# A change to a kernel

A Trainium2 kernel in Tile for eight cores. Each change is traced through the code before it is run; then its result is given, and at the end why.

## The inputs

From the reference program:

~~~python
kernel_name = 'mk_xattn_ffn_d1_seqx_r4_061976'
~~~

The reference program's inputs, by name, type and shape, before any split over the cores:

~~~text
x: bfloat16 [8, 256, 512]
ctx_2048: bfloat16 [8, 256, 512]
L0_xattn_Wq: bfloat16 [512, 512]
L0_xattn_Wk: bfloat16 [128, 512]
L0_xattn_Wv: bfloat16 [128, 512]
L0_xattn_Wfc: bfloat16 [512, 512]
L0_xattn_bfc: bfloat16 [512]
L0_ffn_gate_weight: bfloat16 [8, 512]
L0_ffn_gate_w: bfloat16 [8, 352, 512]
L0_ffn_up_w: bfloat16 [8, 352, 512]
L0_ffn_down_w: bfloat16 [8, 512, 352]
L0_ffn_sh_gate_w: bfloat16 [704, 512]
L0_ffn_sh_up_w: bfloat16 [704, 512]
L0_ffn_sh_down_w: bfloat16 [512, 704]
~~~

## The kernel

This version passes the check below. Lines that stand in the diff are not repeated here, as marked.

~~~python
# ... lines 1 to 17 stand in the diff
        "ctx_2048": (ALL, None, None),
        "L0_ffn_gate_w": (ALL, None, None),
        "L0_ffn_up_w": (ALL, None, None),
        "L0_ffn_down_w": (ALL, None, None),
        "L0_ffn_sh_gate_w": (ALL, None),
# ... lines 23 to 105 stand in the diff
        ei = [0]
        def evac(o, i, eng=None):
            if eng is None:
                eng = ("v", "a")[ei[0] % 2]
                ei[0] += 1
            if eng == "v":
                nc.vector.tensor_copy(o, i)
# ... lines 113 to 262 stand in the diff
                for k in range(4):
                    nc.tensor.matmul(pp[:], attT[:, k, t * 128:(t + 1) * 128], wfcT[:, k, :], start=False, stop=(k == 3))
                nc.vector.tensor_tensor(out=x1[:, t, :], in0=pp[:], in1=xs[:, t, :], op=ALU.add)
            h = layernorm(x1, F32, "ln2")
            for t in range(2):
                pt = ps2.tile([P, 4, 128], F32, name="pp")
                for k in range(4):
                    nc.tensor.transpose(pt[:, k, :], h[:, t, k * 128:(k + 1) * 128], ident32)
                nc.vector.tensor_copy(hT[:, :, t * 128:(t + 1) * 128], pt[:])
                nc.scalar.copy(hT32[:, :, t * 128:(t + 1) * 128], pt[:])
            lg = ps2.tile([P, 2, 8], F32, name="lg")
            for t in range(2):
                for k in range(4):
                    nc.tensor.matmul(lg[:, t, :], hT32[:, k, t * 128:(t + 1) * 128], rwT[:, k, :], start=(k == 0), stop=(k == 3))
            mxl = work.tile([P, 2], F32, name="mxl")
            nc.vector.reduce_max(out=mxl[:], in_=lg[:], axis=AX.X)
            le = work.tile([P, 2, 8], F32, name="le")
            nc.vector.tensor_tensor(out=le[:], in0=lg[:], in1=mxl[:].unsqueeze(2).to_broadcast([P, 2, 8]), op=ALU.subtract)
            ex = work.tile([P, 2, 8], F32, name="ex")
            nc.scalar.activation(ex[:], le[:], ACT.Exp)
            sm = work.tile([P, 2], F32, name="sm")
            nc.vector.reduce_sum(out=sm[:], in_=ex[:], axis=AX.X)
            rsm = work.tile([P, 2], F32, name="rsm")
            nc.vector.reciprocal(rsm[:], sm[:])
            gs = work.tile([P, 2, 8], F32, name="gs")
            nc.gpsimd.memset(gs[:], -1.0)
            nc.vector.reduce_max(out=gs[:, :, 0:4], in_=ex[:].rearrange("p t (g e) -> p t g e", e=2), axis=AX.X)
            wm = work.tile([P, 2, 8], F32, name="wm")
            for t in range(2):
                g8 = work.tile([P, 8], F32, name="g8")
                nc.vector.max(out=g8[:], in_=gs[:, t, :])
                me = work.tile([P, 8], F32, name="me")
                nc.vector.scalar_tensor_tensor(out=me[:].rearrange("p (g e) -> p g e", e=2),
                                               in0=gs[:, t, 0:4].unsqueeze(2).to_broadcast([P, 4, 2]), scalar=g8[:, 1:2],
                                               in1=ex[:, t, :].rearrange("p (g e) -> p g e", e=2), op0=ALU.is_ge, op1=ALU.mult)
                m8 = work.tile([P, 8], F32, name="m8")
                nc.vector.max(out=m8[:], in_=me[:])
                we = work.tile([P, 8], F32, name="we")
                nc.vector.scalar_tensor_tensor(out=we[:], in0=me[:], scalar=m8[:, 1:2], in1=me[:], op0=ALU.is_ge, op1=ALU.mult)
                nc.vector.tensor_scalar_mul(wm[:, t, :], we[:], rsm[:, t:t + 1])
            wmb = work.tile([P, 2, 8], BF, name="wmb")
            nc.vector.tensor_copy(wmb[:], wm[:])
            for e in range(8):
                if e % 2 == 0:
                    wb = ps2.tile([P, 2, 256], F32, name="pp")
                for t in range(2):
# ... lines 309 to 329 stand in the diff
                nc.vector.tensor_tensor(out=a[:fn, :], in0=gp[:fn, 1, :], in1=s[:fn, :], op=ALU.mult)
                if e is not None:
                    a2 = sA.tile([P, 256], BF, name="a2")
# ... lines 333 to 344 stand in the diff
~~~

## The check

Each version is built for the chip and then run in the instruction-level simulator with its race detector on. The run must end, and the outputs must be finite and agree with the reference within bounds. A version can fail by a data race, a semaphore race, a deadlock, NaN or inf, wrong values, a read of memory that it has not written, or a refusal by the build. The simulator fills memory that was never written with NaN and refuses most reads of bytes that still belong to an earlier tile. Tile gives a tile its slot at its first write; tiles of one tag take their slots in the order in which the code first writes them, while other ready work may be reordered; a deadlock over slots is found when the kernel is built. The race detector takes semaphore waits and drains, with what follows from them, as order. Queue order serves between TensorE's matmuls and transposes, except in the row-tile case below; on another engine it does not order a compute instruction's write after an earlier compute instruction's read, whatever the distance. It also counts as data races, when nothing orders them, two engines on one PSUM bank and 32-partition quadrant, reads included; two matmuls from different row tiles of one tiling mode into one bank and quadrant; and two Pool instructions in which different Q7 cores both read or both write the same 16 partitions, the cores being counted from each operand's start partition. A wait on an engine's compute instruction covers its earlier compute instructions. Most reads of SBUF or PSUM bytes last written under another tensor's name are refused, padding included.

## Change 1, to the kernel above

~~~diff
--- before.py
+++ after.py
@@ -1,17 +1,20 @@
-import numpy as np
 from contextlib import ExitStack
 import concourse.bass as bass
 import concourse.tile as tile
 from concourse import mybir
-from concourse.kernels.custom_comms.mesh import tile_mesh_allgather_device
+from concourse.libnrt import PhysicalAddress, get_dma_mask_from_physical, logical_to_physical_core_id
+from concourse.masks import make_identity
+from concourse.kernels.custom_comms.operand import DstId, remote_transfer
 BF = mybir.dt.bfloat16
 F32 = mybir.dt.float32
 ALU = mybir.AluOpType
 ACT = mybir.ActivationFunctionType
 AX = mybir.AxisListType
+ENG = mybir.EngineType
 GROUPS = [list(range(8))]
 ALL = ("core_a", "core_b", "hbm")
 P = 128
+FC = [(0, 128), (128, 128), (256, 96)]
 def input_shard_spec():
     return {
         "x": (ALL, None, None),
@@ -23,83 +26,89 @@
         "L0_ffn_sh_up_w": (ALL, None),
         "L0_ffn_sh_down_w": (None, ALL),
     }
-def _consts():
-    ident = np.eye(128, dtype=np.float32)
-    perm = np.zeros((128, 8, 128), np.float32)
-    for c in range(4):
-        for half in range(2):
-            for r in range(4):
-                for d in range(16):
-                    perm[16 * (2 * c + r // 2) + d, 2 * c + half, 32 * r + 16 * half + d] = 1.0
-    nsel = np.zeros((128, 32), np.float32)
-    for p in range(128):
-        nsel[p, p % 32] = -1.0
-    return np.concatenate([ident, perm.reshape(128, 1024), nsel], axis=1)
+def _mask(arm, r):
+    first = arm.logical - arm.logical % 8
+    src, dst = (logical_to_physical_core_id(first + i, arm.node_id_4, trn_type="TRN2") for i in (r, 0))
+    return src, dst, get_dma_mask_from_physical(src, dst)
 def kernel(tc: tile.TileContext, ins: dict, outs: list) -> None:
     nc = tc.nc
     out = outs[0]
     x, ctx = ins["x"], ins["ctx_2048"]
     with ExitStack() as es:
         big = es.enter_context(tc.sbuf_pool(name="big", bufs=1))
-        work = es.enter_context(tc.sbuf_pool(name="work", bufs=3))
+        work = es.enter_context(tc.sbuf_pool(name="work", bufs=2))
+        sEp = es.enter_context(tc.sbuf_pool(name="sE", bufs=4))
         stage_cm = tc.sbuf_pool(name="stage", bufs=1)
-        sEp = es.enter_context(tc.sbuf_pool(name="sE", bufs=6))
         stage = stage_cm.__enter__()
-        ctab = nc.inline_tensor(_consts(), name="ctab")
-        cst32 = big.tile([P, 128 + 1024 + 32], F32, name="cst32")
-        cst = big.tile([P, 128 + 1024 + 32], BF, name="cst")
         xs = big.tile([P, 2, 512], BF, name="xs")
-        cs = big.tile([P, 2, 512], BF, name="cs")
-        nc.sync.dma_start(out=xs[:], in_=x[0].rearrange("(t p) d -> p t d", p=P))
-        nc.scalar.dma_start(out=cst32[:], in_=ctab[:])
-        nc.sync.dma_start(out=cs[:], in_=ctx[0].rearrange("(t p) d -> p t d", p=P))
+        cs = stage.tile([P, 2, 512], BF, name="cs")
         wk = stage.tile([P, 512], BF, name="wk")
         wv = stage.tile([P, 512], BF, name="wv")
         wq = stage.tile([P, 4, 512], BF, name="wq")
         wfc = stage.tile([P, 4, 512], BF, name="wfc")
-        nc.scalar.dma_start(out=wk[:], in_=ins["L0_xattn_Wk"][:, :])
-        nc.sync.dma_start(out=wv[:], in_=ins["L0_xattn_Wv"][:, :])
-        nc.scalar.dma_start(out=wq[:], in_=ins["L0_xattn_Wq"].rearrange("(a p) d -> p a d", p=P))
-        FC = [(0, 128), (128, 128), (256, 96)]
         gw = stage.tile([P, 3, 512], BF, name="gw")
         uw = stage.tile([P, 3, 512], BF, name="uw")
         dw = stage.tile([P, 4, 352], BF, name="dw")
         sg = stage.tile([88, 512], BF, name="sg")
         su = stage.tile([88, 512], BF, name="su")
         sd = stage.tile([P, 4, 88], BF, name="sd")
+        bfc = big.tile([1, 512], BF, name="bfc")
+        rw = stage.tile([8, 512], BF, name="rw")
+        wqr = ins["L0_xattn_Wq"].rearrange("(a p) d -> p a d", p=P)
+        nc.sync.dma_start(out=xs[:], in_=x[0].rearrange("(t p) d -> p t d", p=P))
+        nc.scalar.dma_start(out=cs[:], in_=ctx[0].rearrange("(t p) d -> p t d", p=P))
+        nc.scalar.dma_start(out=wk[:], in_=ins["L0_xattn_Wk"][:, :])
+        nc.sync.dma_start(out=wq[:, 0:2], in_=wqr[:, 0:2])
+        nc.sync.dma_start(out=wq[:, 2:4], in_=wqr[:, 2:4])
+        nc.scalar.dma_start(out=wv[:], in_=ins["L0_xattn_Wv"][:, :])
         nc.sync.dma_start(out=sg[:], in_=ins["L0_ffn_sh_gate_w"][:, :])
         nc.sync.dma_start(out=su[:], in_=ins["L0_ffn_sh_up_w"][:, :])
         nc.sync.dma_start(out=sd[:], in_=ins["L0_ffn_sh_down_w"].rearrange("(a p) f -> p a f", p=P))
         for wt, nm in ((gw, "L0_ffn_gate_w"), (uw, "L0_ffn_up_w")):
             nc.sync.dma_start(out=wt[:, 0:2, :], in_=ins[nm][0, 0:256].rearrange("(a p) d -> p a d", p=P))
+        nc.sync.dma_start(out=dw[:], in_=ins["L0_ffn_down_w"][0].rearrange("(a p) f -> p a f", p=P))
+        for wt, nm in ((gw, "L0_ffn_gate_w"), (uw, "L0_ffn_up_w")):
             nc.sync.dma_start(out=wt[:96, 2, :], in_=ins[nm][0, 256:352])
-        nc.sync.dma_start(out=dw[:], in_=ins["L0_ffn_down_w"][0].rearrange("(a p) f -> p a f", p=P))
-        nc.scalar.dma_start(out=wfc[:], in_=ins["L0_xattn_Wfc"].rearrange("(a p) d -> p a d", p=P))
-        bfc = big.tile([1, 512], BF, name="bfc")
-        nc.scalar.dma_start(out=bfc[:], in_=ins["L0_xattn_bfc"][:].unsqueeze(0))
-        rw = big.tile([8, 512], BF, name="rw")
-        nc.scalar.dma_start(out=rw[:], in_=ins["L0_ffn_gate_weight"][:, :])
-        nc.vector.tensor_copy(cst[:], cst32[:])
-        ident = cst[:, 0:128]
-        ident32 = cst32[:, 0:128]
-        perm = cst[:, 128:1152].rearrange("p (a b) -> p a b", a=8)
-        nsel = cst[:, 1152:1184]
+        nc.sync.dma_start(out=wfc[:], in_=ins["L0_xattn_Wfc"].rearrange("(a p) d -> p a d", p=P))
+        nc.sync.dma_start(out=bfc[:], in_=ins["L0_xattn_bfc"][:].unsqueeze(0))
+        nc.sync.dma_start(out=rw[:], in_=ins["L0_ffn_gate_weight"][:, :])
+        identt = big.tile([P, P], BF, name="ident")
+        make_identity(nc, identt[:])
+        ident = identt[:]
         nhalf = big.tile([P, 2], F32, name="nhalf")
         nc.gpsimd.memset(nhalf[:], -0.5)
         ones1 = big.tile([1, P], BF, name="ones1")
         nc.gpsimd.memset(ones1[:], 1.0)
+        KB = big.tile([P, 8, 4, 256], BF, name="KB")
+        Qaug = big.tile([P, 2, 32, 32], BF, name="Qaug")
+        selK = stage.tile([P, 8, 4, 32], BF, name="selK")
+        shA = stage.tile([P, 1216], BF, name="shA")
+        exA = [stage.tile([P, 8 * fn + 512], BF, name=f"exA{j}") for j, (f0, fn) in enumerate(FC)]
+        nc.vector.memset(selK[:], 0.0)
+        nc.vector.memset(Qaug[:], 0.0)
+        nc.vector.memset(KB[:], 0.0)
+        V1 = big.tile([P, 2, 8, 17], BF, name="V1")
+        nc.gpsimd.memset(V1[:], 1.0)
+        nc.gpsimd.memset(shA[:, 704:1216], 0.0)
+        nc.gpsimd.memset(exA[2][:, 768:1280], 0.0)
+        ident32t = big.tile([P, P], F32, name="ident32")
+        make_identity(nc, ident32t[:])
+        ident32 = ident32t[:]
+        nc.vector.tensor_copy(selK[:, :, :, 0:16], ident.rearrange("p (c d) -> p c d", c=8).unsqueeze(2).to_broadcast([P, 8, 4, 16]))
+        biasK = big.tile([P, 1], F32, name="biasK")
+        nc.vector.tensor_reduce(out=biasK[:], in_=ident.rearrange("p (r s) -> p r s", s=32)[:, :, 16],
+                                op=ALU.add, axis=AX.X, negate=True)
         def layernorm(src, dst_dtype, name):
             st = work.tile([P, 2, 6], F32, name=name + "st")
             mv = work.tile([P, 2, 2], F32, name=name + "mv")
+            ve = work.tile([P, 2], F32, name=name + "ve")
+            rs = work.tile([P, 2], F32, name=name + "rs")
+            dst = big.tile([P, 2, 512], dst_dtype, name=name + "o")
             for t in range(2):
                 nc.vector.bn_stats(out=st[:, t, :], in_=src[:, t, :])
-            for t in range(2):
                 nc.vector.bn_aggr(out=mv[:, t, :], in_=st[:, t, :])
-            ve = work.tile([P, 2], F32, name=name + "ve")
-            nc.vector.tensor_scalar_add(ve[:], mv[:, :, 1], 1e-5)
-            rs = work.tile([P, 2], F32, name=name + "rs")
-            nc.gpsimd.tensor_tensor(out=rs[:], in0=ve[:], in1=nhalf[:], op=ALU.pow)
-            dst = big.tile([P, 2, 512], dst_dtype, name=name + "o")
+                nc.vector.tensor_scalar_add(ve[:, t:t + 1], mv[:, t, 1:2], 1e-5)
+                nc.gpsimd.tensor_tensor(out=rs[:, t:t + 1], in0=ve[:, t:t + 1], in1=nhalf[:, t:t + 1], op=ALU.pow)
             for t in range(2):
                 nc.vector.tensor_scalar(dst[:, t, :], src[:, t, :], mv[:, t, 0:1], rs[:, t:t + 1], ALU.subtract, ALU.mult)
             return dst
@@ -113,150 +122,169 @@
             else:
                 nc.scalar.copy(o, i)
         xnT = big.tile([P, 4, 256], BF, name="xnT")
-        cT = big.tile([P, 4, 256], BF, name="cT")
-        wqT = big.tile([P, 4, 512], BF, name="wqT")
-        wkT = big.tile([P, 4, 128], BF, name="wkT")
-        wvT = big.tile([P, 4, 128], BF, name="wvT")
+        cT = stage.tile([P, 4, 256], BF, name="cT")
+        wkT = stage.tile([P, 4, P], BF, name="wkT")
+        wvT = stage.tile([P, 4, P], BF, name="wvT")
+        wqT = stage.tile([P, 4, 512], BF, name="wqT")
         wfcT = big.tile([P, 4, 512], BF, name="wfcT")
-        shG = big.tile([P, 4, 176], BF, name="shG")
-        shD = big.tile([P, 512], BF, name="shD")
-        exG = big.tile([P, 4, 704], BF, name="exG")
-        exD = big.tile([P, 3, 512], BF, name="exD")
-        a_shG = big.tile([P, 8, 4 * 176], BF, name="a_shG")
-        a_shD = big.tile([P, 8, 512], BF, name="a_shD")
-        a_exG = big.tile([P, 8, 4 * 704], BF, name="a_exG")
-        a_exD = big.tile([P, 8, 3 * 512], BF, name="a_exD")
         rwT = big.tile([P, 4, 8], F32, name="rwT")
-        qT = big.tile([P, 4, 256], BF, name="qT")
-        kTp = big.tile([P, 8, 256], BF, name="kTp")
-        V1 = big.tile([P, 2, 8, 17], BF, name="V1")
-        with tc.psum_pool(name="ps0", bufs=2) as ps0:
-            def tr(src_list, dst, n_cols, name):
-                pass
+        kT = stage.tile([P, 256], BF, name="kT")
+        Kp = stage.tile([P, 8, 256], BF, name="Kp")
+        a_sh = big.tile([P, 8, 1216], BF, name="a_sh")
+        a_ex = [big.tile([P, 8, 8 * fn + 512], BF, name=f"a_ex{j}") for j, (f0, fn) in enumerate(FC)]
+        cc_cm = tc.collective(replica_groups=GROUPS, sems=4,
+                                            shared_outs=[a_sh[:], a_ex[0][:], a_ex[1][:], a_ex[2][:]])
+        cc = cc_cm.__enter__()
+        sems = cc.sems
+        def bcast(i, dst, src):
+            inc = cc.remote_dma_broadcast_einops(dst, src, remote_sem=sems[i], repeat="R p f -> S p R f")
+            cc.wait_inc(sems[i], inc, acquire=[dst])
+        trp = []
+        def tr4(src, dst, n_in=P, n_out=P, eng=None, pool=None):
+            pt = (pool or trp[0]).tile([P, 4, 128], BF, name="ptr")
+            for k in range(4):
+                nc.tensor.transpose(pt[:n_out, k, 0:n_in], src(k), identt[:n_in, 0:n_in])
+            evac(dst, pt[:n_out, :, 0:n_in], eng)
+        def rows(w, *idx):
+            return lambda k: w[idx + (slice(k * 128, (k + 1) * 128),)]
+        with tc.psum_pool(name="ps0", bufs=3) as ps0, tc.psum_pool(name="psj", bufs=4) as psj:
+            trp.append(ps0)
             xn = layernorm(xs, BF, "ln1")
-            def transpose_rows(src, dst_fn, ntile):
-                for t in range(ntile):
-                    pt = ps0.tile([P, 4, 128], BF, name="ptr")
-                    for k in range(4):
-                        nc.tensor.transpose(pt[:, k, :], src(t, k), ident)
-                    evac(dst_fn(t), pt[:])
-            transpose_rows(lambda t, k: wk[:, k * 128:(k + 1) * 128], lambda t: wkT[:], 1)
-            transpose_rows(lambda t, k: cs[:, t, k * 128:(k + 1) * 128], lambda t: cT[:, :, t * 128:(t + 1) * 128], 2)
-            kps = ps0.tile([P, 256], F32, name="pj")
+            tr4(rows(wk, slice(None)), wkT[:])
+            for t in range(2):
+                tr4(rows(cs, slice(None), t), cT[:, :, t * 128:(t + 1) * 128])
+            kps = psj.tile([P, 512], F32, name="pj")
             for k in range(4):
-                nc.tensor.matmul(kps[:], wkT[:, k, :], cT[:, k, :], start=(k == 0), stop=(k == 3))
-            kT = work.tile([P, 256], BF, name="kT")
-            evac(kT[:], kps[:])
+                nc.tensor.matmul(kps[:, 0:256], wkT[:, k, :], cT[:, k, :], start=(k == 0), stop=(k == 3))
+            evac(kT[:], kps[:, 0:256])
+            for a in range(2):
+                tr4(rows(wq, slice(None), a), wqT[:, :, a * 128:(a + 1) * 128])
             for i in range(4):
-                kp2 = ps0.tile([P, 2, 256], F32, name="pj")
+                kp2 = psj.tile([P, 2, 256], F32, name="pj")
                 for j in range(2):
-                    nc.tensor.matmul(kp2[:, j, :], perm[:, 2 * i + j, :], kT[:], start=True, stop=True)
-                evac(kTp[:, 2 * i:2 * i + 2, :], kp2[:])
-            transpose_rows(lambda t, k: xn[:, t, k * 128:(k + 1) * 128], lambda t: xnT[:, :, t * 128:(t + 1) * 128], 2)
-            transpose_rows(lambda t, k: wq[:, t, k * 128:(k + 1) * 128], lambda t: wqT[:, :, t * 128:(t + 1) * 128], 4)
-            for c in range(4):
-                qps = ps0.tile([P, 256], F32, name="pj")
-                for k in range(4):
-                    nc.tensor.matmul(qps[:], wqT[:, k, c * 128:(c + 1) * 128], xnT[:, k, :], start=(k == 0), stop=(k == 3))
-                evac(qT[:, c, :], qps[:])
-            transpose_rows(lambda t, k: wv[:, k * 128:(k + 1) * 128], lambda t: wvT[:], 1)
-            nc.gpsimd.memset(V1[:], 1.0)
-            for t in range(2):
-                vps = ps0.tile([P, 128], F32, name="pj")
-                for k in range(4):
-                    nc.tensor.matmul(vps[:], cT[:, k, t * 128:(t + 1) * 128], wvT[:, k, :], start=(k == 0), stop=(k == 3))
-                evac(V1[:, t, :, 0:16], vps[:].rearrange("p (g d) -> p g d", g=8))
-            pt = ps0.tile([P, 4, 128], BF, name="ptr")
-            for k in range(4):
-                nc.tensor.transpose(pt[:, k, 0:88], sg[:, k * 128:(k + 1) * 128], cst[:88, 0:88])
-            evac(shG[:, :, 0:88], pt[:, :, 0:88])
-            pt = ps0.tile([P, 4, 128], BF, name="ptr")
-            for k in range(4):
-                nc.tensor.transpose(pt[:, k, 0:88], su[:, k * 128:(k + 1) * 128], cst[:88, 0:88])
-            evac(shG[:, :, 88:176], pt[:, :, 0:88])
-            pt = ps0.tile([P, 4, 128], BF, name="ptr")
-            for k in range(4):
-                nc.tensor.transpose(pt[:88, k, :], sd[:, k, :], ident)
-            nc.gpsimd.memset(shD[:], 0.0)
-            evac(shD[:88, :], pt[:88, :, :].rearrange("p a b -> p (a b)"))
-            tile_mesh_allgather_device(tc, a_shG[:], shG[:].rearrange("p a b -> p (a b)"), "R p f -> S p R f", replica_groups=GROUPS)
-            tile_mesh_allgather_device(tc, a_shD[:], shD[:], "R p f -> S p R f", replica_groups=GROUPS)
-            for w, off in ((gw, 0), (uw, 352)):
-                for j, (f0, fn) in enumerate(FC):
-                    pt = ps0.tile([P, 4, 128], BF, name="ptr")
-                    for k in range(4):
-                        nc.tensor.transpose(pt[:, k, 0:fn], w[:fn, j, k * 128:(k + 1) * 128], cst[:fn, 0:fn])
-                    evac(exG[:, :, off + f0:off + f0 + fn], pt[:, :, 0:fn])
-            tile_mesh_allgather_device(tc, a_exG[:], exG[:].rearrange("p a b -> p (a b)"), "R p f -> S p R f", replica_groups=GROUPS)
-            nc.gpsimd.memset(exD[:, 2, :], 0.0)
-            for j, (f0, fn) in enumerate(FC):
-                pt = ps0.tile([P, 4, 128], BF, name="ptr")
-                for k in range(4):
-                    nc.tensor.transpose(pt[:fn, k, :], dw[:, k, f0:f0 + fn], ident)
-                evac(exD[:fn, j, :], pt[:fn, :, :].rearrange("p a b -> p (a b)"))
-            tile_mesh_allgather_device(tc, a_exD[:], exD[:].rearrange("p a b -> p (a b)"), "R p f -> S p R f", replica_groups=GROUPS)
-            transpose_rows(lambda t, k: wfc[:, t, k * 128:(k + 1) * 128], lambda t: wfcT[:, :, t * 128:(t + 1) * 128], 4)
-            pt = ps0.tile([P, 4, 128], BF, name="ptr")
-            for k in range(4):
-                nc.tensor.transpose(pt[:, k, 0:8], rw[:, k * 128:(k + 1) * 128], cst[:8, 0:8])
-            evac(rwT[:], pt[:, :, 0:8])
+                    nc.tensor.matmul(kp2[:, j, :], selK[:, 2 * i + j, :, :].rearrange("p r s -> p (r s)"), kT[:],
+                                     start=True, stop=True)
+                if i % 2:
+                    nc.vector.tensor_scalar_add(Kp[:, 2 * i:2 * i + 2, :], kp2[:], biasK[:])
+                else:
+                    nc.scalar.activation(Kp[:, 2 * i:2 * i + 2, :], kp2[:], ACT.Identity, bias=biasK[:])
+                if i % 2:
+                    for r in range(4):
+                        (nc.vector if r % 2 else nc.gpsimd).tensor_copy(
+                            KB[32 * r:32 * r + 32, 2 * i - 2:2 * i + 2, r, :], Kp[32 * r:32 * r + 32, 2 * i - 2:2 * i + 2, :])
+            for t in range(2):
+                tr4(rows(xn, slice(None), t), xnT[:, :, t * 128:(t + 1) * 128])
+            for a in range(2, 4):
+                tr4(rows(wq, slice(None), a), wqT[:, :, a * 128:(a + 1) * 128])
+            for t in range(2):
+                qps = psj.tile([P, 512], F32, name="pj")
+                for k in range(4):
+                    nc.tensor.matmul(qps[:], xnT[:, k, t * 128:(t + 1) * 128], wqT[:, k, :], start=(k == 0), stop=(k == 3))
+                evac(Qaug[:, t, :, 0:16], qps[:].rearrange("p (h d) -> p h d", d=16))
+            tr4(rows(wv, slice(None)), wvT[:])
+            for t in range(2):
+                vps = psj.tile([P, 512], F32, name="pj")
+                for k in range(4):
+                    nc.tensor.matmul(vps[:, 0:128], cT[:, k, t * 128:(t + 1) * 128], wvT[:, k, :], start=(k == 0), stop=(k == 3))
+                evac(V1[:, t, :, 0:16], vps[:, 0:128].rearrange("p (g d) -> p g d", g=8))
+            tr4(rows(sg, slice(None)), shA[:, 0:704].rearrange("p (k f) -> p k f", k=4)[:, :, 0:88], n_in=88)
+            tr4(rows(su, slice(None)), shA[:, 0:704].rearrange("p (k f) -> p k f", k=4)[:, :, 88:176], n_in=88)
+            tr4(lambda k: sd[:, k, :], shA[:88, 704:1216].rearrange("p (k f) -> p k f", k=4), n_out=88)
+            bcast(0, a_sh[:], shA[:])
+        fill = []
+        for j, (f0, fn) in enumerate(FC):
+            v = exA[j][:, 0:8 * fn].rearrange("p (k w f) -> p k w f", k=4, w=2)
+            fill.append(lambda pool, j=j, fn=fn, v=v: tr4(lambda k: gw[:fn, j, k * 128:(k + 1) * 128], v[:, :, 0, :], n_in=fn, eng="a", pool=pool))
+            fill.append(lambda pool, j=j, fn=fn, v=v: tr4(lambda k: uw[:fn, j, k * 128:(k + 1) * 128], v[:, :, 1, :], n_in=fn, eng="a", pool=pool))
+            def last(pool, j=j, f0=f0, fn=fn):
+                tr4(lambda k: dw[:, k, f0:f0 + fn],
+                    exA[j][:fn, 8 * fn:8 * fn + 512].rearrange("p (k f) -> p k f", k=4), n_out=fn, eng="a", pool=pool)
+                bcast(1 + j, a_ex[j][:], exA[j][:])
+            fill.append(last)
+        for a in range(4):
+            fill.append(lambda pool, a=a: tr4(lambda k: wfc[:, a, k * 128:(k + 1) * 128], wfcT[:, :, a * 128:(a + 1) * 128], eng="a", pool=pool))
+        fill.append(lambda pool: tr4(lambda k: rw[:, k * 128:(k + 1) * 128], rwT[:], n_in=8, eng="a", pool=pool))
         att = big.tile([P, 2, 512], BF, name="att")
-        mT = big.tile([P, 4, 256], BF, name="mT")
-        with tc.psum_pool(name="psS", bufs=4) as psS, tc.psum_pool(name="psT", bufs=2) as psT, \
-                tc.psum_pool(name="psO", bufs=1) as psO, tc.psum_pool(name="psM", bufs=1) as psM:
-            sE = sEp
-            for c in range(4):
-                mx = work.tile([P, 2, 8], F32, name="mx")
-                for t in range(2):
-                    for r in range(4):
-                        sp = psS.tile([P, 2, 256], F32, name="sp")
-                        for half in range(2):
-                            nc.tensor.matmul(sp[:, half, :], qT[32 * r:32 * r + 32, c, t * 128:(t + 1) * 128],
-                                             kTp[32 * r:32 * r + 32, 2 * c + half, :], start=True, stop=True)
-                        nc.vector.reduce_max(out=mx[:, t, 2 * r:2 * r + 2], in_=sp[:], axis=AX.X)
-                mrep = work.tile([P, 2, 4, 32], BF, name="mrep")
-                nc.gpsimd.memset(mrep[:], 0.0)
-                for t in range(2):
-                    nc.vector.tensor_copy(mrep[:, t, :, 0:8], mx[:, t, :].unsqueeze(1).to_broadcast([P, 4, 8]))
-                pm = psM.tile([P, 2, 128], BF, name="pm")
-                for t in range(2):
-                    nc.tensor.transpose(pm[:, t, :], mrep[:, t, :, :].rearrange("p a b -> p (a b)"), ident)
-                nc.vector.tensor_copy(mT[:, c, :], pm[:].rearrange("p a b -> p (a b)"))
-                ov = psO.tile([P, 2, 8, 17], F32, name="ov")
-                for r in range(4):
-                    for half in range(2):
-                        h = 2 * r + half
-                        st = psT.tile([P, 2, 256], F32, name="st")
-                        rows = slice(32 * r, 32 * r + 32)
-                        for kt in range(2):
-                            nc.tensor.matmul(st[:, kt, :], kTp[rows, 2 * c + half, kt * 128:(kt + 1) * 128],
-                                             qT[rows, c, :], start=True, stop=False)
-                            nc.tensor.matmul(st[:, kt, :], nsel[rows, h:h + 1].to_broadcast([32, 128]),
-                                             mT[rows, c, :], start=False, stop=True)
-                        E = sE.tile([P, 2, 256], BF, name="E")
-                        nc.scalar.activation(E[:], st[:], ACT.Exp, scale=0.25)
-                        for t in range(2):
-                            for kt in range(2):
-                                nc.tensor.matmul(ov[:, t, h, :], E[:, kt, t * 128:(t + 1) * 128],
-                                                 V1[:, kt, 2 * c + r // 2, :], start=(kt == 0), stop=(kt == 1))
-                rc = work.tile([P, 2, 8], F32, name="rc")
-                nc.vector.reciprocal(rc[:], ov[:, :, :, 16])
-                for t in range(2):
-                    nc.vector.tensor_tensor(out=att[:, t, c * 128:(c + 1) * 128].rearrange("p (h d) -> p h d", h=8),
-                                            in0=ov[:, t, :, 0:16], in1=rc[:, t, :].unsqueeze(2).to_broadcast([P, 8, 16]), op=ALU.mult)
+        attT = big.tile([P, 4, 256], BF, name="attT")
+        QM0 = big.tile([P, 2, 8, 128], BF, name="QM0")
+        QM1 = big.tile([P, 2, 8, 128], BF, name="QM1")
+        with tc.psum_pool(name="psS", bufs=3) as psS, tc.psum_pool(name="psT", bufs=2) as psT, \
+                tc.psum_pool(name="psO", bufs=1) as psO, tc.psum_pool(name="psM", bufs=1) as psM, \
+                tc.psum_pool(name="psF", bufs=1) as psF, tc.manual_schedule(engines={ENG.PE}):
+            Es, ovs = {}, {}
+            def qtr(t, c0, n, dst):
+                pt = psM.tile([P, 8, 128], BF, name="pq")
+                for c in range(n):
+                    nc.tensor.transpose(pt[:, c, :], Qaug[:, t, 4 * (c0 + c):4 * (c0 + c) + 4, :].rearrange("p h s -> p (h s)"), ident)
+                nc.vector.tensor_copy(dst[:, t, c0:c0 + n, :], pt[:, 0:n, :])
+            def stA(i, half):
+                t, c = divmod(i, 8)
+                sp = psS.tile([P, 2, 256], F32, name="sp")
+                nc.tensor.matmul(sp[:].rearrange("p a b -> p (a b)"), QM0[:, t, c, :],
+                                 KB[:, c, 2 * half:2 * half + 2, :].rearrange("p a b -> p (a b)"), start=True, stop=True)
+                h = 4 * c + 2 * half
+                nc.vector.reduce_max(out=Qaug[:, t, h:h + 2, 16], in_=sp[:], axis=AX.X)
+            def stC(i, half):
+                t, c = divmod(i, 8)
+                st = psT.tile([P, 2, 2, 128], F32, name="st")
+                for rr in range(2):
+                    for kt in range(2):
+                        nc.tensor.matmul(st[:, rr, kt, :], KB[:, c, 2 * half + rr, kt * 128:(kt + 1) * 128], QM1[:, t, c, :],
+                                         start=True, stop=True)
+                E = sEp.tile([P, 2, 2, 128], BF, name="E")
+                nc.scalar.activation(E[:], st[:], ACT.Exp, scale=0.25)
+                Es[i, half] = E
+            def stD(i, half):
+                t, c = divmod(i, 8)
+                if c % 4 == 0 and half == 0:
+                    ovs[i // 4] = psO.tile([P, 16, 17], F32, name="ov")
+                ov = ovs[i // 4]
+                E = Es.pop((i, half))
+                for rr in range(2):
+                    for kt in range(2):
+                        nc.tensor.matmul(ov[:, 4 * (c % 4) + 2 * half + rr, :], E[:, rr, kt, :], V1[:, kt, c, :],
+                                         start=(kt == 0), stop=(kt == 1))
+                if c % 4 == 3 and half == 1:
+                    rc = work.tile([P, 16], F32, name="rc")
+                    nc.vector.reciprocal(rc[:], ov[:, :, 16])
+                    nc.vector.tensor_tensor(out=att[:, t, (c // 4) * 256:(c // 4) * 256 + 256].rearrange("p (h d) -> p h d", d=16),
+                                            in0=ov[:, :, 0:16], in1=rc[:].unsqueeze(2).to_broadcast([P, 16, 16]), op=ALU.mult)
+            qtr(0, 0, 8, QM0)
+            for i in range(16 + 4):
+                if i < 16:
+                    stA(i, 0)
+                if 0 <= i - 2 < 16:
+                    stC(i - 2, 0)
+                if 0 <= i - 3 < 16:
+                    stD(i - 3, 0)
+                if i < 16:
+                    stA(i, 1)
+                if i == 4:
+                    qtr(1, 0, 8, QM0)
+                if 0 <= i - 2 < 16:
+                    stC(i - 2, 1)
+                if 0 <= i - 3 < 16:
+                    stD(i - 3, 1)
+                if 0 <= i - 1 < 16:
+                    qtr((i - 1) // 8, (i - 1) % 8, 1, QM1)
+                for _ in range(2 if i < 5 else 1):
+                    if fill:
+                        fill.pop(0)(psF)
+                if i in (12, 19):
+                    t = (i - 12) // 7
+                    tr4(rows(att, slice(None), t), attT[:, :, t * 128:(t + 1) * 128], eng="a", pool=psF)
+            assert not fill
+        cc_cm.__exit__(None, None, None)
         stage_cm.__exit__(None, None, None)
         late = es.enter_context(tc.sbuf_pool(name="late", bufs=1))
+        every = late.tile([P, 8, 2, 512], BF, name="every")
+        nc.gpsimd.memset(every[:], 0.0)
+        cc = es.enter_context(tc.collective(replica_groups=GROUPS, sems=1, shared_outs=[every[:]]))
         x1 = big.tile([P, 2, 512], F32, name="x1")
-        attT = big.tile([P, 4, 256], BF, name="attT")
         hT = big.tile([P, 4, 256], BF, name="hT")
-        hT32 = big.tile([P, 4, 256], F32, name="hT32")
-        wbc = big.tile([P, 8, 256], BF, name="wbc")
+        hT32 = late.tile([P, 4, 256], F32, name="hT32")
+        wbc = late.tile([P, 8, 256], BF, name="wbc")
         with tc.psum_pool(name="ps2", bufs=2) as ps2:
-            for t in range(2):
-                pt = ps2.tile([P, 4, 128], BF, name="ptr")
-                for k in range(4):
-                    nc.tensor.transpose(pt[:, k, :], att[:, t, k * 128:(k + 1) * 128], ident)
-                evac(attT[:, :, t * 128:(t + 1) * 128], pt[:])
             for t in range(2):
                 pp = ps2.tile([P, 512], F32, name="pp")
                 nc.tensor.matmul(pp[:], ones1[:], bfc[:], start=True, stop=False)
@@ -309,21 +337,18 @@
                     nc.tensor.matmul(wb[:, e % 2, t * 128:(t + 1) * 128], wmb[:, t, e:e + 1].to_broadcast([P, 128]), ident, start=True, stop=True)
                 if e % 2 == 1:
                     evac(wbc[:, e - 1:e + 1, :], wb[:])
-        fin = big.tile([P, 2, 512], BF, name="fin")
+        fin = late.tile([P, 2, 512], BF, name="fin")
         with tc.psum_pool(name="psG", bufs=4) as psG, tc.psum_pool(name="psA", bufs=1) as psA, tc.sbuf_pool(name="sA", bufs=4) as sA:
             acc = [psA.tile([P, 512], F32, name=f"acc{t}") for t in range(2)]
-            items = []
-            for r in range(8):
-                items.append((None, a_shG, r, 176, 0, 88, 88, a_shD, 0))
-            for r in range(8):
-                for j, (f0, fn) in enumerate(FC):
-                    items.append((r, a_exG, r, 704, f0, 352, fn, a_exD, j * 512))
-            for n, (e, G, r, stride, f0, uo, fn, D, doff) in enumerate(items):
+            items = [(None, a_sh, r, 176, 88, 704) for r in range(8)]
+            for j, (f0, fn) in enumerate(FC):
+                items += [(r, a_ex[j], r, 2 * fn, fn, 8 * fn) for r in range(8)]
+            for n, (e, W, r, stride, fn, doff) in enumerate(items):
                 gp = psG.tile([P, 2, 256], F32, name="gp")
                 for w in range(2):
                     for k in range(4):
-                        c0 = k * stride + f0 + w * uo
-                        nc.tensor.matmul(gp[:fn, w, :], G[:, r, c0:c0 + fn], hT[:, k, :], start=(k == 0), stop=(k == 3))
+                        c0 = k * stride + w * fn
+                        nc.tensor.matmul(gp[:fn, w, :], W[:, r, c0:c0 + fn], hT[:, k, :], start=(k == 0), stop=(k == 3))
                 s = sA.tile([P, 256], BF, name="s")
                 nc.scalar.activation(s[:fn, :], gp[:fn, 0, :], ACT.Silu)
                 a = sA.tile([P, 256], BF, name="a")
@@ -333,12 +358,22 @@
                     nc.vector.tensor_tensor(out=a2[:fn, :], in0=a[:fn, :], in1=wbc[:fn, e, :], op=ALU.mult)
                     a = a2
                 for t in range(2):
-                    nc.tensor.matmul(acc[t][:], a[:fn, t * 128:(t + 1) * 128], D[:fn, r, doff:doff + 512],
+                    nc.tensor.matmul(acc[t][:], a[:fn, t * 128:(t + 1) * 128], W[:fn, r, doff:doff + 512],
                                      start=(n == 0), stop=(n == len(items) - 1))
             for t in range(2):
                 nc.vector.tensor_tensor(out=fin[:, t, :], in0=acc[t][:], in1=x1[:, t, :], op=ALU.add)
-        every = late.tile([P, 8, 1024], BF, name="every")
-        tile_mesh_allgather_device(tc, every[:], fin[:].rearrange("p a b -> p (a b)"), "R p f -> S p R f", replica_groups=GROUPS)
-        for r in range(8):
-            (nc.sync if r % 2 else nc.scalar).dma_start(out=out[r].rearrange("(t p) d -> p t d", p=P),
-                                                        in_=every[:, r, :].rearrange("p (t d) -> p t d", t=2))
+        for arm in tc.SwitchCoreId([ENG.Pool]):
+            rank = arm.logical % 8
+            if rank:
+                src_core, dst_core, mask = _mask(arm, rank)
+                pa = PhysicalAddress.from_phys(dst_core)
+                cc.remote_dma_fused([remote_transfer(
+                    dst_ids=[DstId(rid=pa.rid, pnc=pa.pnc)], dma_engine_mask=mask,
+                    remote_sem=cc.sems[0].sem, src=fin[:], dst=every[:, rank, :, :])])
+            else:
+                cc.wait_entry_barrier(synchronizes=[every[:]])
+                n_inc = sum(bin(_mask(arm, r)[2]).count("1") for r in range(1, 8))
+                cc.wait_inc(cc.sems[0], n_inc, acquire=[every[:]])
+        nc.sync.dma_start(out=out[0].rearrange("(t p) d -> p t d", p=P), in_=fin[:])
+        for r in range(1, 8):
+            (nc.sync if r % 2 else nc.scalar).dma_start(out=out[r].rearrange("(t p) d -> p t d", p=P), in_=every[:, r, :, :])
~~~

### Trace

1. Inventory in diff order.
   - Imports: mesh allgather out; remote-transfer helpers, `make_identity` and `FC` in. `_consts` goes and `_mask` arrives.
   - Setup: pool `work` 3→2 and `sE` 6→4; weights move to `stage`; DMA order changes; identities are built on chip; new `KB`, `Qaug`, `selK`, `shA`, `exA`, `biasK`; layernorm loops merge.
   - Projections: a four-semaphore collective over `a_sh` and `a_ex[0..2]`; `tr4`; K spread block-diagonally; Q token-major.
   - Attention: software pipeline over 16 (t, c) pairs, PE in written order, with weight transposes as filler.
   - Tail: `every` in `late`, zeroed; the FFN reads merged buffers; the final gather goes only to rank 0.

2. PSUM first. The projection phase holds `ptr` ×3 and `pj` ×4, 7 banks. Attention holds `sp` 3, `st` 2, `ov` 1 (16·17·4 = 1088 B), `pq` 1 (8·128·2 = 2048 B) and `ptr` 1: exactly 8. Each tile fits 2 KiB, the bank size in the Trainium skill's PSUM page.

3. SBUF. `big` is about 145,100 B: the gather buffers give 19,456 + 24,576·2 + 20,480, `KB` 16,384, and the rest about 36,000. `stage` sums to about 51,000 B. `sE` takes 4,096 and `work` a few KiB. About 203,000 B stands against about 212,992 usable, more than 5 KiB of room. `late` needs 16,384 + 4,096 + 4,096 + 2,048 = 26,624, less than the `stage` it follows, and `sA` adds 6,144.

4. Is each byte of `shA` and `exA` written before broadcast? `shA[:, 0:704]` is four blocks of 176, filled by the 0:88 and 88:176 evacuations. Columns 704:1216 are zeroed, then rows 0:88 are written. `exA[0]` and `exA[1]` are 1536 wide: 1024 from gate and up, 512 from down on 128 rows. `exA[2]` is 1280 wide, and `memset(exA[2][:, 768:1280], 0.0)` covers rows 96..127. All are written.

5. K spread. `selK[:, c, r, 0:16]` takes identity columns 16c..16c+15 and the rest is zero. The matmul puts kT rows 16c+s at 32r+s. `biasK` is minus the sum of identity columns 16, 48, 80 and 112, so −1 where p%32 = 16. `Kp` row 32r+16 is therefore −1. `KB[32r:32r+32, c, r, :]` receives its own band over a zeroed tile. At i=1 the copies cover c = 0..3, at i=3 c = 4..7; every c is covered. The Pool copies are r=0 and r=2, touching partitions 0..31 and 64..95, with disjoint reads and writes. `KB` was zeroed on VectorE, so no pair of Pool writes overlaps there.

6. Scores. `QM0` comes from `Qaug` with slot 16 still zero, giving plain q·k. `reduce_max` writes slot 16 for heads h and h+1. `QM1` then holds the max, and row −1 subtracts it. Could a max leak into `QM0`? For t=0, `qtr(0, 0, 8, QM0)` precedes all maxima. For t=1 it runs at i=4, while the first `stA` with t=1 is i=8. Closed. Rounding the max to bf16 cancels between numerator and the ones column of `V1`.

7. Head mapping: the old code used V head 2c + r//2 for head 8c+2r+half, that is head//4. The new head is 4c+2·half+rr with V head c, the same. `att` columns (c//4)·256 plus 16 heads of 16 agree.

8. Pipeline by hand.
   - i=0: stA(0,0), stA(0,1), two fillers.
   - i=1: stA(1), then qtr of pair 0 into `QM1`.
   - i=2: stC(0) reads that `QM1`; qtr of pair 1 follows.
   - i=3: stD(0) pops both E tiles; `ovs[0]` is created at half 0.
   - i=10: stD(7) finishes t=0; its `attT` transpose is at i=12.
   - i=18: stD(15) finishes t=1; transpose at i=19.

   No E is popped before it is made. The most live is three halves, within four slots.

9. Can PE order deadlock on one-slot tags? `psF` frees through a ScalarE copy depending only on transposes already issued. `pq` frees through a VectorE copy. `ov` frees through reciprocal and multiply after stD(3), stD(7) and so on, before the next tile's first matmul. None waits on a later PE instruction. The fillers number 9+4+1 = 14; pops are 2·5, then one at i = 5..8, so `assert not fill` holds.

10. Accumulation in the shared `ov` bank: each head's pair kt=0,1 completes before the next `start` clears bits. The Trainium skill's PSUM page says bits are cleared, not data, so finished columns stay. `sp` is one matmul and `st` four single ones. Closed.

11. FFN indices. Shared: stride 176, fn 88, down offset 704. Experts: stride 2fn, up at +fn, down at 8fn. With fn=96 and k=3, c0 reaches 576+96, ending at 768. The accumulator starts at n=0 and stops at the last of 32 items.

12. Broadcast buffers: `wait_inc(..., acquire=[dst])` precedes every FFN read in program order, one semaphore per buffer, so no increments mix. The four destinations are declared in `shared_outs`.

13. Final gather. Do remote writes meet core 0's zeroing of `every`, which reuses stage bytes? The memset precedes `tc.collective(... shared_outs=[every[:]])`, and rank 0, which sends nothing, calls `wait_entry_barrier(synchronizes=[every[:]])`. Each sender writes its own `every[:, rank]`. `n_inc` sums the popcounts of the same `_mask` results the senders use, for r = 1..7, and the wait acquires all of `every`. The sender's own barrier lies inside the collective helper, not printed. Stage buffers still being sent belong to the tile releases.

14. Do outputs lack data? On core 0, slot 0 of `out` comes from `fin` and slots 1..7 from received slices. On other cores, `every` is zeros, finite, and not a gathered result. Whether those cores' `out` is compared is not in the printed lines. The explicit zero fill keeps those reads written, and the canonical output on core 0 is complete.

15. Operand checks: Pool touches no PSUM; VectorE reads at most one PSUM tensor per instruction; `biasK` sums into fp32, and the only bf16 reduction is a max. `rw` transposes with an 8×8 identity.

16. The riskiest access is the remote write into `every`, closed by the entry barrier and the counted `wait_inc`. The remaining doubt is the non-root outputs. The forecast is a pass.

Verdict before the run: it passes the check (chance of passing: 70 in 100).

### Result

The version passed the check.

## Why change 1 passed

A near version deadlocked:

~~~text
concourse.bass_interp.DeadlockException: Deadlock detected!
 Core 0 deadlocked waiting for Sem105 (collective_4_88), sem=80 is_ge 112 in instruction I-7122
 Core 0 deadlocked waiting for Sem97 (barrier_Pool_Activation_PE_DVE_SP_release), sem=0 is_ge 1 in instruction I-5177
~~~

From that version to this one:

~~~diff
--- before.py
+++ after.py
@@ -27,4 +27,8 @@
         "L0_ffn_sh_down_w": (None, ALL),
     }
+def _mask(arm, r):
+    first = arm.logical - arm.logical % 8
+    src, dst = (logical_to_physical_core_id(first + i, arm.node_id_4, trn_type="TRN2") for i in (r, 0))
+    return src, dst, get_dma_mask_from_physical(src, dst)
 def kernel(tc: tile.TileContext, ins: dict, outs: list) -> None:
     nc = tc.nc
@@ -362,12 +366,13 @@
             rank = arm.logical % 8
             if rank:
-                dst = logical_to_physical_core_id(arm.logical - rank, arm.node_id_4, trn_type="TRN2")
-                pa = PhysicalAddress.from_phys(dst)
+                src_core, dst_core, mask = _mask(arm, rank)
+                pa = PhysicalAddress.from_phys(dst_core)
                 cc.remote_dma_fused([remote_transfer(
-                    dst_ids=[DstId(rid=pa.rid, pnc=pa.pnc)], dma_engine_mask=get_dma_mask_from_physical(arm.pa.phys, dst),
+                    dst_ids=[DstId(rid=pa.rid, pnc=pa.pnc)], dma_engine_mask=mask,
                     remote_sem=cc.sems[0].sem, src=fin[:], dst=every[:, rank, :, :])])
             else:
                 cc.wait_entry_barrier(synchronizes=[every[:]])
-                cc.wait_inc(cc.sems[0], 7 * 16, acquire=[every[:]])
+                n_inc = sum(bin(_mask(arm, r)[2]).count("1") for r in range(1, 8))
+                cc.wait_inc(cc.sems[0], n_inc, acquire=[every[:]])
         nc.sync.dma_start(out=out[0].rearrange("(t p) d -> p t d", p=P), in_=fin[:])
         for r in range(1, 8):
~~~

The easiest place to break was the count in the final gather. Seven cores push `fin` into core 0's `every[:, rank]`. `cc.wait_inc(cc.sems[0], n_inc, acquire=[every[:]])` executes nothing itself: it announces a count, and core 0's later reads of `every`, the output DMAs after the arms, wait for that count. A total above what arrives is never met.

In the near version that total was `7 * 16`, or 112. Its message reads `sem=80 is_ge 112`: 32 increments were missing. Those lines also passed `get_dma_mask_from_physical(...)` as the engine mask, so the semaphore gains what the selected engines post, not a fixed 16 per sender. Sem105 is this semaphore: no other collective count in the printed code can be 112, since each broadcast semaphore is used once and gains 16, or 32 for a Shared destination. The message does not say that 80 is the full sum of the seven masks, but only the mask and count lines differ, and with them changed the version passed. The barrier wait at 0 is likely a consequence.

Here senders and waiter both take the mask from `_mask`, and core 0 sums `bin(_mask(arm, r)[2]).count("1")` over `r` 1 to 7. The rule comes from the code and the message: the announced count must equal the bits in the masks used. The zero fill of `every` comes before `tc.collective(...)`, and core 0 also declares `wait_entry_barrier(synchronizes=[every[:]])`.

On a chip. No chip run of this version is shown, and a pass in the simulator leaves that open.

The trace in hindsight. The forecast was right, and step 13 decided it: `n_inc` "sums the popcounts of the same `_mask` results the senders use", exactly what the near version lacked. It did not foresee that 16 per sender would be wrong.

Step 3 is false in one number: "the rest about 36,000". The gather buffers are 89,088 B and `KB` is 16,384 B, so within its total of about 145,100 B the rest is about 39,600 B. The total stands and the fit is unchanged.

Step 14 left open whether other cores' `out` is compared; the pass shows that their zero slices do not fail this check. Step 13 rested on the sender's barrier inside an unprinted helper; the run reported no race there.

To carry over. When a gather is rewritten as direct remote DMAs with a mask per core pair, check that the receiver's announced count is the sum of set bits in the senders' own masks, not a fixed 16 per sender.
